# A change to a kernel

A Trainium2 kernel in raw Bass. Each change is traced through the code before it is run; then its result is given, and at the end why.

## The inputs

The reference program's inputs, by name, type and shape:

~~~text
L0_attn_x: float32 [8, 512, 128]
L0_attn_ln_g: float32 [128]
L0_attn_ln_b: float32 [128]
L0_attn_Wq: float32 [128, 128]
L0_attn_bq: float32 [128]
L0_attn_Wk: float32 [128, 128]
L0_attn_bk: float32 [128]
L0_attn_Wv: float32 [128, 128]
L0_attn_bv: float32 [128]
L0_attn_Wp: float32 [128, 128]
L0_attn_Wo: float32 [128, 128]
L0_attn_bo: float32 [128]
L0_attn_u_bias: float32 [16, 8]
L0_attn_v_bias: float32 [16, 8]
L0_ffn_rW: float32 [128, 8]
L0_ffn_rb: float32 [8]
L0_ffn_W1: float32 [8, 128, 512]
L0_ffn_b1: float32 [8, 512]
L0_ffn_W2: float32 [8, 512, 128]
L0_ffn_b2: float32 [8, 128]
L0_ffn_sW1: float32 [2, 128, 512]
L0_ffn_sb1: float32 [2, 512]
L0_ffn_sW2: float32 [2, 512, 128]
L0_ffn_sb2: float32 [2, 128]
L0_c: float32 [8, 128]
L0_wmod: float32 [128, 768]
L1_attn_Wq: float32 [128, 128]
L1_attn_Wk: float32 [128, 128]
L1_attn_Wv: float32 [128, 128]
L1_attn_Wo: float32 [128, 128]
L1_attn_lq1: float32 [8]
L1_attn_lk1: float32 [8]
L1_attn_lq2: float32 [8]
L1_attn_lk2: float32 [8]
L1_ffn_router_w: float32 [8, 128]
L1_ffn_router_b: float32 [8]
L1_ffn_w1: float32 [8, 128, 512]
L1_ffn_b1: float32 [8, 512]
L1_ffn_w2: float32 [8, 512, 128]
L1_ffn_b2: float32 [8, 128]
L1_ffn_gamma: float32 [128]
L1_ffn_beta: float32 [128]
L1_c: float32 [8, 128]
L1_wmod: float32 [128, 768]
~~~

## The kernel

This version passes the check below. Parts that the changes do not touch are left out, as marked.

~~~python
import math
from contextlib import ExitStack
import concourse.bass as bass
from concourse import mybir
F32 = mybir.dt.float32
BF16 = mybir.dt.bfloat16
ALU = mybir.AluOpType
ACT = mybir.ActivationFunctionType
AX_X = mybir.AxisListType.X
P = 128
B = 8
S = 512
D = 128
NB = S // P
HG = 4
GH = 4
DH = 8
NG = B * HG
PARTS = 6
KC = PARTS * DH
KM = 96
# ... lines 22 to 26 left out
HC = HID // P
NE = 8
NSH = 2
AW = S + 2
SCALE = DH ** -0.5
# ... lines 32 to 38 left out
def build(nc, a, out):
    with ExitStack() as ctx:
        def sb(name, shape, dt=F32, scope=ctx):
            return scope.enter_context(nc.sbuf_tensor(name, shape, dt))
        def sem(name):
            return ctx.enter_context(nc.semaphore(name))
# ... lines 45 to 63 left out
        identb = sb("identb", [P, P], BF16)
        masks = sb("masks", [P, 4 * P + 1], BF16)
        mask_t_low, mask_low, mask_up = masks[:, 0:P], masks[:, 2 * P:3 * P], masks[:, 3 * P:4 * P + 1]
# ... lines 67 to 103 left out
        out_bank = ctx.enter_context(nc.psum_tensor("outsum", [P, S], F32))
        bank = [pairs[i // 2][:, (i % 2) * S:(i % 2 + 1) * S] for i in range(6)] + [turn_bank, out_bank]
# ... lines 106 to 153 left out
        def setup_v(v):
# ... lines 155 to 220 left out
            src = wpt
            for i in range(3):
# ... lines 223 to 227 left out
                src = wp_rest
# ... lines 229 to 231 left out
        def setup_a(act):
            act.wait_ge(load_const, 16 * len(const_loads))
            nc.scalar.activation(silu_a[:, :], ct[:, :, :].rearrange("p l b -> p (l b)"), ACT.Exp,
                                 scale=-1.0).then_inc(setup_act, 1)
# ... lines 236 to 238 left out
        def setup_t(pe):
            pe.wait_ge(load_const, 16 * len(const_loads))
            pe.wait_ge(setup_dve, sat(S_DVE, "silu"))
            for layer in range(2):
                for m in range(6):
                    c0 = (layer * 6 + m) * B
                    mm = nc.tensor.matmul(bank[0][:, c0:c0 + B], wmod[:, layer, m * P:(m + 1) * P],
# ... lines 246 to 282 left out
        def load_q_stack(sp, dst, src, done):
            row = 0
            for part, copies in Q_RUNS:
                sp.dma_start(dst[row:row + copies * DH].rearrange("k h n -> k (h n)"),
                             src[part].unsqueeze(0).broadcast_to([copies, DH, GH * S])).then_inc(done, 16)
                row += copies * DH
        def load_k_stack(sp, dst, src, done):
            row = 0
            for run in K_RUNS:
                sp.dma_start(dst[row:row + run * DH].rearrange("k h n -> k (h n)"),
                             src[0:run].rearrange("i d n -> (i d) n")).then_inc(done, 16)
# ... lines 294 to 300 left out
            def at(self, value):
                return value + self.credit
# ... lines 303 to 306 left out
            def at(self, step, b):
                return self.credit * (b + 1) + self.steps.index(step) + 1
        class Layernorm:
# ... lines 310 to 314 left out
            def mean(self, src, pe_steps):
                nc.tensor.matmul(self.stat[:, :], mean_w[:, :], src[:, :], start=True, stop=True).then_inc(pe_steps.sem, 1)
# ... lines 317 to 327 left out
            def exp(self, act, tag, b, act_steps):
                act.wait_ge(act_steps.sem, act_steps.at(f"{tag}_log", b))
                nc.scalar.activation(self.rstd[:, :], self.log_var[:, :], ACT.Exp, scale=-0.5).then_inc(act_steps.sem, 1)
# ... lines 331 to 333 left out
            def center(self, v, tag, b, src, pe_steps, dve_steps):
                v.wait_ge(pe_steps.sem, pe_steps.at(f"{tag}_mean", b))
                nc.vector.tensor_tensor(self.centered[:, :], src[:, :], self.stat[:, :], ALU.subtract).then_inc(dve_steps.sem, 1)
            def norm(self, v, tag, b, act_steps, dve_steps):
                v.wait_ge(act_steps.sem, act_steps.at(f"{tag}_rstd", b))
                nc.vector.tensor_tensor(self.normed[:, :], self.centered[:, :], self.rstd[:, :], ALU.mult).then_inc(dve_steps.sem, 1)
            def affine(self, v, tag, b, dst, mul, add, dve_steps):
                v.wait_ge(dve_steps.sem, dve_steps.at(f"{tag}_norm", b))
                nc.vector.tensor_scalar(dst[:, :], self.normed[:, :], mul, add, ALU.mult, ALU.add).then_inc(dve_steps.sem, 1)
        ln0 = Layernorm("ln0_", bank[6])
        ln1 = Layernorm("ln1_", bank[7])
        def split_part(queue, eng, i, src, parts, remainder, steps, tag, b):
            if i:
                src = remainder
                queue.wait_ge(steps.sem, steps.at(f"{tag}_r{i}", b))
            eng.tensor_tensor(parts[i][:, :], src[:, :], ones_col[:, :].broadcast_to([P, S]), ALU.mult).then_inc(steps.sem, 1)
            if i < 2:
                queue.wait_ge(steps.sem, steps.at(f"{tag}_{i + 1}", b))
                eng.tensor_tensor(remainder[:, :], src[:, :], parts[i][:, :], ALU.subtract).then_inc(steps.sem, 1)
# ... lines 353 to 432 left out
        def proj_v(v):
# ... lines 434 to 444 left out
            def biases(b):
                v.wait_ge(p2_pe.sem, p2_pe.at("q", b))
                ve.tensor_scalar(qu[:, :], bank[0][:, :], qu_bias[:, :], SCALE, ALU.add, ALU.mult).then_inc(p2_dve.sem, 1)
                v.wait_ge(p2_pool.sem, p2_pool.at("qv_3", b - 1))
                ve.tensor_scalar(qv[:, :], bank[0][:, :], qv_bias[:, :], SCALE, ALU.add, ALU.mult).then_inc(p2_dve.sem, 1)
# ... lines 450 to 453 left out
                ve.tensor_tensor(edge_prod[:, 0:S - 1], qu[:, 0:S - 1], kt[:, 1:S], ALU.mult).then_inc(p2_dve.sem, 1)
# ... lines 455 to 495 left out
        def proj_pool(g):
            def split_weights(e, count):
# ... lines 498 to 501 left out
                for i, (hi_e, lo_e, whole_e) in enumerate((up_parts, down_parts)):
                    nc.gpsimd.tensor_tensor(hi_e, whole_e, ones, ALU.mult).then_inc(weight_parts.sem, 1)
# ... lines 504 to 515 left out
        def proj_a(act):
            def values(b):
                act.wait_ge(v_stored.sem, v_stored.at(32 * b))
                act.wait_ge(p2_pe.sem, p2_pe.at("v_t", b))
                nc.scalar.activation(vt[:, :], bank[2][:, :], ACT.Identity, bias=col["bv"]).then_inc(p2_act.sem, 1)
                act.wait_ge(p2_pe.sem, p2_pe.at("v_x", b))
                for t in range(NB):
                    last = nc.scalar.copy(vx[:, :, t, :, 0:DH],
                                          bank[3][:, t * P:(t + 1) * P].rearrange("p (g h d) -> p g h d", g=HG, h=GH))
                last.then_inc(p2_act.sem, 1)
            def edges(b):
                act.wait_ge(edge_stored.sem, edge_stored.at(16 * b))
                act.wait_ge(p2_pe.sem, p2_pe.at("edge", b))
                nc.scalar.copy(edge[:, 0:S - 1], bank[5][:, 0:S - 1]).then_inc(p2_act.sem, 1)
# ... lines 530 to 552 left out
        def proj_t(pe):
            def turn(b):
                pe.wait_ge(x_loaded.sem, x_loaded.at(16 * (b + 1)))
                pe.wait_ge(p0_dve.sem, p0_dve.at("x_t", b - 1))
                for t in range(NB):
                    mm = nc.tensor.transpose(bank[4][:, t * P:(t + 1) * P], x_tok[:, t, :], ident[:, :])
                mm.then_inc(p0_pe.sem, 1)
# ... lines 560 to 570 left out
            def project_v(b):
                pe.wait_ge(p2_act.sem, p2_act.at("v_x", b - 1))
                nc.tensor.matmul(bank[2][:, :], w0[:, 2 * P:3 * P], xn[:, :], start=True, stop=True).then_inc(p2_pe.sem, 1)
                for t in range(NB):
                    nc.tensor.matmul(bank[3][:, t * P:(t + 1) * P], xn[:, t * P:(t + 1) * P], w0[:, 3 * P:4 * P],
                                     start=True, stop=False)
                    mm = nc.tensor.matmul(bank[3][:, t * P:(t + 1) * P], ones_row[:, :], rows[:, 0:P],
                                          start=False, stop=True)
                mm.then_inc(p2_pe.sem, 1)
# ... lines 580 to 607 left out
        def layer0_heads():
# ... lines 609 to 613 left out
            RING = 21
# ... lines 615 to 637 left out
            def first(g):
# ... lines 639 to 687 left out
            def pair_free(pe, g, idx, rotates):
                at, group = idx - 3, g
                while True:
                    if at < 0:
                        at, group = at + RING, group - 1
# ... lines 693 to 696 left out
                if kind == "score":
                    pe.wait_ge(exp_done.sem, exp_done.at(UNITS0 * group + n + 1))
                else:
                    pe.wait_ge(rot_used.sem, rot_used.at(2 * (GH * (group + 1) + n) + 2))
            def pe_rotate(pe, n, r, par, h, pair):
                if h == 0:
                    pe.wait_ge(pos_loaded[par].sem, pos_loaded[par].at(2 * LOAD_DMAS * (r + 1)))
                for k in range(2):
                    mm = nc.tensor.matmul(pair[:, k * S:(k + 1) * S], wps[par][:, h, k * P:(k + 1) * P], qvs[par][:, h, :],
                                          start=True, stop=True)
                mm.then_inc(rot_ready.sem, 1)
            def turn_block(g, s, jb):
                ib, h = s // GH, s % GH
# ... lines 710 to 713 left out
            def pe_unit(pe, g, r, par, s, rotates):
                ib, h = s // GH, s % GH
                i0 = ib * P
# ... lines 717 to 750 left out
                nc.tensor.matmul(up_ap, lo_up, pe_hi[:, i0:S], start=False, stop=False, skip_group_check=True)
                nc.tensor.matmul(pair[:, S - P:S], identb[:, :], mask_low, start=False, stop=True, skip_group_check=True)
                n_up = P + 1 if ib < NB - 1 else P
                nc.tensor.matmul(pair[:, S:S + n_up], identb[:, :], mask_up[:, 0:n_up], start=False, stop=True,
                                 skip_group_check=True).then_inc(score_ready.sem, 1)
            def pe_turn(pe, g, s):
                pe.wait_ge(diag_added.sem, diag_added.at(UNITS0 * g + s + 1))
                turn_free(pe, g, s)
                for jb in range(NB):
                    mm = turn_block(g, s, jb)
                mm.then_inc(turned.sem, 1)
# ... lines 762 to 764 left out
            def pe_pv(pe, g, r, par, ib):
                pe.wait_ge(kept.sem, kept.at(UNITS0 * g + GH * (ib + 1)))
                if ib == 0:
                    pe.wait_ge(val_loaded[par].sem, val_loaded[par].at(16 * (r + 1)))
                    pe.wait_ge(out_copied.sem, out_copied.at(g))
                for jb in range(NB):
                    for h in range(GH):
                        mm = nc.tensor.matmul(out_bank[32 * h:32 * h + 32, ib * P:(ib + 1) * P], val[par][:, jb, h, :],
                                              prob_t[ib % 2][:, h, jb, :], start=(jb == 0), stop=(jb == NB - 1),
                                              skip_group_check=True)
                mm.then_inc(pv_done.sem, 1)
            def pe_group(pe, g, r, par, nxt):
                for s in range(UNITS0):
# ... lines 778 to 783 left out
                    if s == LAG and not first(g):
# ... lines 785 to 787 left out
            def pe_all(pe):
# ... lines 789 to 794 left out
                with pe.Fori(1, NG // 2 - 1) as r:
# ... lines 796 to 804 left out
            def dve_rotation(v, n, h, pair):
                for k, (dst, table) in enumerate(((rot_c, rot_cos), (rot_s, rot_sin))):
# ... lines 807 to 809 left out
                    nc.vector.tensor_tensor(dst[h % 2][:, :], pair[:, k * S:(k + 1) * S], table[:, :],
                                            ALU.mult).then_inc(rot_used.sem, 1)
            def dve_max(v, g, par, s):
                ib = s // GH
# ... lines 814 to 817 left out
                nc.vector.tensor_reduce(neg_max[par][:, s:s + 1], pair[:, S - (ib + 1) * P:2 * S - ib * P], AX_X,
                                        ALU.max, negate=True).then_inc(max_done.sem, 1)
            def dve_diag(v, g, s):
                i0 = (s // GH) * P
                v.wait_ge(exp_done.sem, exp_done.at(UNITS0 * g + s + 1))
                nc.vector.tensor_tensor(prob[s % 4][:, i0:i0 + P], prob[s % 4][:, i0:i0 + P],
                                        prob[s % 4][:, i0 + P:i0 + 2 * P], ALU.add).then_inc(diag_added.sem, 1)
# ... lines 825 to 828 left out
            def dve_out(v, g):
                v.wait_ge(pv_done.sem, pv_done.at(NB * (g + 1)))
                v.wait_ge(out_stored.sem, out_stored.at(16 * g))
                nc.vector.tensor_copy(out_sb[:, :], out_bank[:, :]).then_inc(out_copied.sem, 1)
            def dve_group(v, g, par, nxt):
                for t in range(UNITS0):
                    if t == NM_SLOT and not first(g):
# ... lines 836 to 841 left out
                    if t == LAG + 1 and not first(g):
# ... lines 843 to 846 left out
            def dve_all(v):
# ... lines 848 to 856 left out
                with v.Fori(1, NG // 2 - 1) as r:
# ... lines 858 to 879 left out
            def pool_group(g, group, nxt):
# ... lines 881 to 883 left out
            def pool_all(g):
# ... lines 885 to 893 left out
                with g.Fori(1, NG // 2 - 1) as r:
# ... lines 895 to 898 left out
            def act_exp(act, g, par, s):
                ib = s // GH
# ... lines 901 to 903 left out
                nc.scalar.activation(prob[s % 4][:, :], pair[:, S - (ib + 1) * P:2 * S - ib * P], ACT.Exp,
                                     bias=neg_max[par][:, s:s + 1]).then_inc(exp_done.sem, 1)
            def act_keep(act, g, s):
                ib, h = s // GH, s % GH
                act.wait_ge(turned.sem, turned.at(UNITS0 * g + s + 1))
                act.wait_ge(pv_done.sem, pv_done.at(NB * g + ib - 1))
                nc.scalar.copy(prob_t[ib % 2][:, h].rearrange("p b n -> p (b n)"), turn_bank[:, :]).then_inc(kept.sem, 1)
# ... lines 911 to 916 left out
            def act_all(act):
                act_group(act, 0, 0)
                act_group(act, 1, 1)
                with act.Fori(1, NG // 2) as r:
# ... lines 921 to 980 left out
        def three_stages(eng, stage1, stage2, both):
            stage1(0)
            both(0, 1, None)
            with eng.Fori(1, B - 1) as b:
# ... lines 985 to 987 left out
        def ffn_sp(sp):
            def loads(b):
# ... lines 990 to 993 left out
                for hg in range(HG):
                    sp.dma_start(negm[32 * hg:32 * hg + 32, :], groups(nm_d, b)[hg].unsqueeze(0).broadcast_to([DH, GH, S])
# ... lines 996 to 1035 left out
            def last(b):
# ... lines 1037 to 1040 left out
            three_stages(sp, stage1, last, both)
            for stored, dmas in ((x2_stored, 16), (v1_stored, 16), (q1_stored, stack_dmas), (k1_stored, stack_dmas)):
                sp.wait_ge(stored.sem, stored.at(dmas * B))
        def ffn_v(v):
            ve = nc.vector
            def merge(b):
                v.wait_ge(merge_loaded.sem, merge_loaded.at(merge_dmas * (b + 1)))
                ve.scalar_tensor_tensor(out=new_max[:, :], in0=negm[:, :], scalar=-1.0, in1=edge_in[:, :],
                                        op0=ALU.mult, op1=ALU.max).then_inc(f1_dve.sem, 1)
                v.wait_ge(f1_dve.sem, f1_dve.at("new_max", b))
                ve.scalar_tensor_tensor(out=arg[:, 0, :], in0=negm[:, :], scalar=-1.0, in1=new_max[:, :],
                                        op0=ALU.mult, op1=ALU.subtract).then_inc(f1_dve.sem, 1)
                ve.tensor_tensor(arg[:, 1, :], edge_in[:, :], new_max[:, :], ALU.subtract).then_inc(f1_dve.sem, 1)
            def merged(b):
                v.wait_ge(f1_act.sem, f1_act.at("w_b", b))
                ve.tensor_tensor(num[:, :], num[:, :], wgt[:, 0, :], ALU.mult).then_inc(f1_dve.sem, 1)
                ve.tensor_tensor(head[:, :], v_next[:, :], wgt[:, 1, :], ALU.mult).then_inc(f1_dve.sem, 1)
# ... lines 1058 to 1062 left out
                ve.tensor_tensor(head[:, :], num[:, :], new_max[:, :], ALU.mult).then_inc(f1_dve.sem, 1)
            def residual1(b):
                v.wait_ge(f1_pe.sem, f1_pe.at("attn", b))
                v.wait_ge(mod0_loaded.sem, mod0_loaded.at(16 * (b + 1)))
                ve.tensor_scalar(new_max[:, :], bank[6][:, :], col["bo"], modv[:, GA:GA + 1], ALU.add,
                                 ALU.mult).then_inc(f1_dve.sem, 1)
# ... lines 1069 to 1073 left out
            def router(b):
# ... lines 1075 to 1077 left out
                ve.tensor_reduce(top[:, :], logits[:, :, :], AX_X, ALU.max).then_inc(f1_dve.sem, 1)
                v.wait_ge(f1_dve.sem, f1_dve.at("top", b))
                ve.tensor_tensor(raw[:, :, :], logits[:, :, :], top[:, :].unsqueeze(2).broadcast_to([P, NB, NE]),
                                 ALU.subtract).then_inc(f1_dve.sem, 1)
                other = logits[:, :, :].unsqueeze(2).broadcast_to([P, NB, NE, NE])
                this = logits[:, :, :].unsqueeze(3).broadcast_to([P, NB, NE, NE])
# ... lines 1084 to 1088 left out
                ve.tensor_tensor(eq_v, eq_v, tie_low[:, :].unsqueeze(1).broadcast_to([P, NB, NE * NE]),
                                 ALU.mult).then_inc(f1_dve.sem, 1)
# ... lines 1091 to 1093 left out
                ve.tensor_reduce(rank[:, :, :], cmp_gt[:, :, :, :], AX_X, ALU.add).then_inc(f1_dve.sem, 1)
# ... lines 1095 to 1098 left out
                ve.tensor_tensor(w_tok[:, :, :], raw[:, :, :], rank[:, :, :], ALU.mult).then_inc(f1_dve.sem, 1)
                v.wait_ge(f1_dve.sem, f1_dve.at("raw", b))
                ve.tensor_reduce(raw_sum[:, :], w_tok[:, :, :], AX_X, ALU.add).then_inc(f1_dve.sem, 1)
# ... lines 1102 to 1104 left out
                ve.tensor_tensor(w_tok[:, :, :], w_tok[:, :, :], top[:, :].unsqueeze(2).broadcast_to([P, NB, NE]),
                                 ALU.mult).then_inc(f1_dve.sem, 1)
# ... lines 1107 to 1128 left out
            def shared(b):
# ... lines 1130 to 1132 left out
                ve.tensor_scalar(moe[:, :], bank[4][:, :], sh_bias[:, :], 1.0 / NSH, ALU.add, ALU.mult).then_inc(f2_dve.sem, 1)
            def weigh(b, i):
# ... lines 1135 to 1138 left out
                ve.tensor_tensor(term[i % 2][:, :], bank[4 + i % 2][:, :], w_all[:, EXPERTS[i], :],
                                 ALU.mult).then_inc(weighted.sem, 1)
            def residual2(b):
                v.wait_ge(summed.sem, summed.at(NE * (b + 1)))
                v.wait_ge(x2_stored.sem, x2_stored.at(16 * b))
                ve.scalar_tensor_tensor(out=x2[:, :], in0=moe[:, :], scalar=mod_kept[:, GB:GB + 1], in1=x1_kept[:, :],
                                        op0=ALU.mult, op1=ALU.add).then_inc(f2_dve.sem, 1)
# ... lines 1146 to 1206 left out
            def last(b):
# ... lines 1208 to 1216 left out
            three_stages(v, stage1, last, both)
        def ffn_pool(g):
            def den_merge(b):
                g.wait_ge(f1_act.sem, f1_act.at("w_b", b))
                nc.gpsimd.tensor_tensor(den[:, :], den[:, :], wgt[:, 0, :], ALU.mult).then_inc(f1_pool.sem, 1)
# ... lines 1222 to 1243 left out
        def ffn_a(act):
            def merge(b):
                for i, name in enumerate(("arg_a", "arg_b")):
                    act.wait_ge(f1_dve.sem, f1_dve.at(name, b))
                    nc.scalar.activation(wgt[:, i, :], arg[:, i, :], ACT.Exp).then_inc(f1_act.sem, 1)
            def router(b):
                act.wait_ge(f1_dve.sem, f1_dve.at("below", b))
                nc.scalar.activation(raw[:, :, :], raw[:, :, :], ACT.Exp).then_inc(f1_act.sem, 1)
# ... lines 1252 to 1259 left out
            def values(b):
                act.wait_ge(f3_pe.sem, f3_pe.at("v_x", b))
                act.wait_ge(v1_stored.sem, v1_stored.at(16 * b))
                for t in range(NB):
                    src = bank[7][:, t * P:(t + 1) * P].rearrange("p (g h d) -> p g h d", g=HG, h=2)
                    for x in range(2):
                        last_copy = nc.scalar.copy(vx1[:, :, t, x:GH:2, 0:2 * DH], src)
                last_copy.then_inc(f3_act.sem, 1)
# ... lines 1268 to 1272 left out
            def both(b, ahead, behind):
                for i in range(NX):
# ... lines 1275 to 1285 left out
                    if i == 6 and behind is not None:
                        values(behind)
                    if i == 8 and ahead is not None:
                        router(ahead)
            def last(b):
                ln1.square(act, "d", b, f3_dve, f3_act)
                ln1.root(act, "d", b, f3_pe, f3_act)
                values(b)
            act.wait_ge(f_init, 3)
            three_stages(act, stage1, last, both)
        def ffn_t(pe):
# ... lines 1297 to 1305 left out
            def down(b, i):
# ... lines 1307 to 1318 left out
                for c in range(HC):
# ... lines 1320 to 1324 left out
                    mm = nc.tensor.matmul(out_ap, w_hi, lo, start=False, stop=(c == HC - 1 and i != 0))
                mm.then_inc(down_done.sem, 1)
# ... lines 1327 to 1332 left out
            def router(b):
                pe.wait_ge(f1_dve.sem, f1_dve.at("c_mod", b))
                for t in range(NB):
                    nc.tensor.matmul(bank[6][:, t * NE:(t + 1) * NE], ht[:, t * P:(t + 1) * P], router_w[:, :],
                                     start=True, stop=False)
                    mm = nc.tensor.matmul(bank[6][:, t * NE:(t + 1) * NE], ones_row[:, :], rows[:, P:P + NE],
                                          start=False, stop=True)
                mm.then_inc(f1_pe.sem, 1)
            def turn_weights(b):
                pe.wait_ge(f1_dve.sem, f1_dve.at("w_tok", b))
                for t in range(NB):
                    mm = nc.tensor.transpose(bank[6][0:NE, t * P:(t + 1) * P], w_tok[:, t, :], ident[:, :])
                mm.then_inc(f1_pe.sem, 1)
# ... lines 1346 to 1355 left out
            def project_v(b):
                pe.wait_ge(f3_dve.sem, f3_dve.at("k", b))
                for t in range(NB):
                    mm = nc.tensor.matmul(bank[7][:, t * P:(t + 1) * P], h2[:, t * P:(t + 1) * P], w1w[:, 2 * P:3 * P],
                                          start=True, stop=True)
                mm.then_inc(f3_pe.sem, 1)
# ... lines 1362 to 1394 left out
                    turn_weights(ahead)
            def last(b):
                mean_d(b)
                ln1.var(pe, "d", b, f3_act, f3_pe)
                project_q(b)
                project_k(b)
                project_v(b)
            three_stages(pe, stage1, last, both)
        H1_BUFS = 4
        EXP_BANKS = 2
        MAX_BANKS = 4
        h1_scope = ExitStack()
        q_h1 = [sb(f"q_h1{i}", [P, GH, S], BF16, h1_scope) for i in range(H1_BUFS)]
        k_h1 = [sb(f"k_h1{i}", [P, GH, S], BF16, h1_scope) for i in range(H1_BUFS)]
        val_h1 = [sb(f"val_h1{i}", [P, NB, GH, 32], F32, h1_scope) for i in range(H1_BUFS)]
        prob_h1 = [sb(f"prob_h1{i}", [P, GH, S], F32, h1_scope) for i in range(2)]
        row_max1 = sb("row_max1", [P, GH, NB], F32, h1_scope)
        max_pad1 = sb("max_pad1", [P, NB, P], BF16, h1_scope)
        neg_max1 = sb("neg_max1", [KM + GH, S], BF16, h1_scope)
        out_sb1 = sb("out_sb1", [P, S], F32, h1_scope)
        h1_scope.close()
        h1_init = sem("h1_init")
        H1_INIT = 1 + H1_BUFS * (2 + GH)
        h1_loaded = [Count(f"h1_loaded{i}") for i in range(H1_BUFS)]
        h1_max_ready = Count("h1_max_ready")
        h1_max_used = Count("h1_max_used")
        h1_padded = Count("h1_padded")
        h1_turned = Count("h1_turned")
        h1_negated = Count("h1_negated")
        h1_neg_max = Count("h1_neg_max")
        h1_exp_ready = Count("h1_exp_ready")
        h1_exp_used = Count("h1_exp_used")
# ... lines 1427 to 1433 stand in the diff
            return g + 1, (k + 1) % H1_BUFS, r + (k + 1) // H1_BUFS
        def h1_sp(sp):
            def load(g, k):
                load_q_stack(sp, q_h1[k], one(qs1_d, g), h1_loaded[k].sem)
                load_k_stack(sp, k_h1[k], one(ks1_d, g), h1_loaded[k].sem)
                sp.dma_start(val_h1[k][:, :, :, :].rearrange("p t h d -> p (t h d)"), one(vx1_d, g)).then_inc(h1_loaded[k].sem, 16)
            def group(g, k, r):
                sp.wait_ge(h1_copied.sem, h1_copied.at(g + 1))
                sp.dma_start(one(o1_d, g), out_sb1[:, :]).then_inc(h1_stored.sem, 16)
                if not isinstance(g, int):
                    sp.wait_ge(h1_pv_done.sem, h1_pv_done.at(NB * (g + 1)))
                    load(g + H1_BUFS, k)
            sp.wait_ge(h1_init, H1_INIT)
            for k in range(H1_BUFS):
                load(k, k)
            with sp.Fori(0, NG // H1_BUFS - 1) as r:
                for k in range(H1_BUFS):
                    group(H1_BUFS * r + k, k, r)
            for k in range(H1_BUFS):
# ... lines 1453 to 1469 stand in the diff
                for ib in range(NB):
# ... lines 1471 to 1488 stand in the diff
                for h in range(GH):
                    mm = nc.tensor.matmul(out_bank[32 * h:32 * h + 32, j0:S], val_h1[k][:, jb, h, :],
                                          prob_h1[jb % 2][:, h, j0:S], start=(jb == 0), stop=(jb == NB - 1),
                                          skip_group_check=True)
                mm.then_inc(h1_pv_done.sem, 1)
# ... lines 1494 to 1514 stand in the diff
            with pe.Fori(1, NG // H1_BUFS - 1) as r:
                for k in range(H1_BUFS):
                    group(H1_BUFS * r + k, k, r)
            r = NG // H1_BUFS - 1
            for k in range(H1_BUFS):
                group(H1_BUFS * r + k, k, r)
# ... lines 1521 to 1556 stand in the diff
                ve.memset(q_h1[k][:, :, :], 0.0).then_inc(h1_init, 1)
                ve.memset(k_h1[k][:, :, :], 0.0).then_inc(h1_init, 1)
            v.wait_ge(h1_init, 1 + 2 * H1_BUFS)
            for k in range(H1_BUFS):
# ... lines 1561 to 1587 stand in the diff
        num2, den2 = [tsb(f"num2_{i}", [P, S]) for i in range(2)], [tsb(f"den2_{i}", [P, S]) for i in range(2)]
        rec2 = [tsb(f"rec2_{i}", [P, S]) for i in range(2)]
        diff, diff_normed, limited = tsb("diff", [P, S]), tsb("diff_normed", [P, S]), tsb("limited", [P, S])
        x3, x3_kept, x3_late, x4 = tsb("x3", [P, S]), tsb("x3_kept", [P, S]), tsb("x3_late", [P, S]), tsb("x4", [P, S])
        modt, modt_out = tsb("modt", [P, 6]), tsb("modt_out", [P, 6])
        h3 = tsb("h3", [P, S])
        act_hid = tsb("act_hid", [P, HC, S])
        ffn_out, final = tsb("ffn_out", [P, S]), tsb("final", [P, S])
        out_tok = tsb("out_tok", [P, NB, D])
        ln2 = Layernorm("ln2_", bank[4], tail_scope)
        tail_scope.close()
        den_loaded, num_loaded = Count("den_loaded"), Count("num_loaded")
        x1_loaded, modt_loaded, modt_out_loaded = Count("x1_loaded"), Count("modt_loaded"), Count("modt_out_loaded")
        out_done = Count("out_done")
        t0_dve = Steps("t0_dve", "r_0", "r_1", "n_0", "n_1", "diff")
        t1_dve = Steps("t1_dve", "o_limit", "o_norm")
        t1_act = Steps("t1_act", "o_square", "o_log", "o_rstd")
        t1_pe = Steps("t1_pe", "o_var")
        t2_dve = Steps("t2_dve", "x3", "e_center", "e_norm", "e_mod")
        t2_act = Steps("t2_act", "e_square", "e_log", "e_rstd")
        t2_pe = Steps("t2_pe", "attn", "e_mean", "e_var")
        t3_dve = Steps("t3_dve", "keep_x3", "y", "f_center")
        t4_dve = Steps("t4_dve", "f_norm", "f_mod", "x4")
        hand_dve = Steps("hand_dve", "x3")
        t3_act = Steps("t3_act", "relu0", "relu1", "relu2", "relu3", "f_square")
        t4_act, t4_pe = Steps("t4_act", "f_log", "f_rstd"), Steps("t4_pe", "f_var")
        t5_act, t5_pe = Steps("t5_act", "out"), Steps("t5_pe", "out")
        t3_pe = Steps("t3_pe", "up0", "up1", "up2", "up3", "down", "f_mean")
        out_v = out.rearrange("b (t p) d -> b p t d", p=P)
        TAIL_STAGES = 6
        def tail_sp(sp):
            def load_sums(b):
                sp.wait_ge(t0_dve.sem, t0_dve.at("diff", b - 1))
# ... lines 1621 to 1636 left out
            def body(merge_of, norm_of, _, expert_of, final_of, out_of):
# ... lines 1638 to 1647 left out
            with sp.Fori(TAIL_STAGES - 1, B) as t:
# ... lines 1649 to 1652 left out
        def tail_v(v):
# ... lines 1654 to 1657 left out
            def merge(b):
                v.wait_ge(num_loaded.sem, num_loaded.at(32 * (b + 1)))
                v.wait_ge(t0_dve.sem, t0_dve.at("r_0", b))
                ve.scalar_tensor_tensor(out=num2[0][:, :], in0=num2[0][:, :], scalar=lam_cols[:, 0:1],
                                        in1=rec2[0][:, :], op0=ALU.mult, op1=ALU.mult).then_inc(t0_dve.sem, 1)
                v.wait_ge(t0_dve.sem, t0_dve.at("r_1", b))
                ve.tensor_tensor(num2[1][:, :], num2[1][:, :], rec2[1][:, :], ALU.mult).then_inc(t0_dve.sem, 1)
                v.wait_ge(t0_dve.sem, t0_dve.at("n_1", b))
                v.wait_ge(t1_dve.sem, t1_dve.at("o_norm", b - 1))
                ve.scalar_tensor_tensor(out=diff[:, :], in0=num2[1][:, :], scalar=lam_cols[:, 1:2], in1=num2[0][:, :],
                                        op0=ALU.mult, op1=ALU.add).then_inc(t0_dve.sem, 1)
            def diff_norm(b):
                v.wait_ge(t1_act.sem, t1_act.at("o_rstd", b))
                ve.scalar_tensor_tensor(out=limited[:, :], in0=bank[4][:, :], scalar=lam_cols[:, 2:3],
                                        in1=ln2.rstd[:, :], op0=ALU.is_lt, op1=ALU.mult).then_inc(t1_dve.sem, 1)
                v.wait_ge(t1_dve.sem, t1_dve.at("o_limit", b))
                v.wait_ge(t2_pe.sem, t2_pe.at("attn", b - 1))
                ve.scalar_tensor_tensor(out=diff_normed[:, :], in0=diff[:, :], scalar=1.0 - LAMBDA_INIT,
                                        in1=limited[:, :], op0=ALU.mult, op1=ALU.mult).then_inc(t1_dve.sem, 1)
            def residual3(b):
# ... lines 1678 to 1681 left out
                ve.scalar_tensor_tensor(out=x3[:, :], in0=bank[6][:, :], scalar=modt[:, GA:GA + 1], in1=xt[:, :],
                                        op0=ALU.mult, op1=ALU.add).then_inc(t2_dve.sem, 1)
# ... lines 1684 to 1698 left out
            def residual4(b):
# ... lines 1700 to 1703 left out
                ve.scalar_tensor_tensor(out=x4[:, :], in0=final[:, :], scalar=modt_out[:, GB:GB + 1],
                                        in1=x3_late[:, :], op0=ALU.mult, op1=ALU.add).then_inc(t4_dve.sem, 1)
# ... lines 1706 to 1709 left out
            def body(merge_of, norm_of, project_of, expert_of, final_of, _):
# ... lines 1711 to 1736 left out
            with v.Fori(TAIL_STAGES - 1, B) as t:
# ... lines 1738 to 1740 left out
        def tail_a(act):
# ... lines 1742 to 1745 left out
            def output(b):
                act.wait_ge(t5_pe.sem, t5_pe.at("out", b))
                act.wait_ge(out_done.sem, out_done.at(16 * b))
                nc.scalar.copy(out_tok[:, :, :].rearrange("p t d -> p (t d)"), bank[5][:, :]).then_inc(t5_act.sem, 1)
            def body(_, norm_of, project_of, expert_of, final_of, out_of):
# ... lines 1751 to 1779 left out
            with act.Fori(TAIL_STAGES - 1, B) as t:
# ... lines 1781 to 1783 left out
        def tail_t(pe):
# ... lines 1785 to 1797 left out
            def down(b):
                pe.wait_ge(t4_act.sem, t4_act.at("f_log", b - 1))
                for c in range(HC):
                    pe.wait_ge(t3_act.sem, t3_act.at(f"relu{c}", b))
                    mm = nc.tensor.matmul(bank[7][:, :], down1_w[:, c, :], act_hid[:, c, :], start=(c == 0),
                                          stop=(c == HC - 1))
                mm.then_inc(t3_pe.sem, 1)
            def turn(b):
                pe.wait_ge(t4_dve.sem, t4_dve.at("x4", b))
                pe.wait_ge(t5_act.sem, t5_act.at("out", b - 1))
                for t in range(NB):
                    mm = nc.tensor.transpose(bank[5][:, t * P:(t + 1) * P], x4[:, t * P:(t + 1) * P], ident[:, :])
                mm.then_inc(t5_pe.sem, 1)
            def body(_, norm_of, project_of, expert_of, final_of, out_of):
# ... lines 1812 to 1835 left out
            with pe.Fori(TAIL_STAGES - 1, B) as t:
# ... lines 1837 to 1839 left out
        h0 = layer0_heads()
        @block.sync
        def _(sp):
# ... lines 1843 to 1846 left out
            h0[0](sp)
# ... lines 1848 to 1854 left out
        def _(pe):
# ... lines 1856 to 1859 left out
            h0[1](pe)
# ... lines 1861 to 1867 left out
        def _(v):
# ... lines 1869 to 1872 left out
            h0[2](v)
# ... lines 1874 to 1880 left out
        def _(g):
# ... lines 1882 to 1885 left out
            h0[3](g)
# ... lines 1887 to 1891 left out
        def _(act):
# ... lines 1893 to 1896 left out
            h0[4](act)
# ... lines 1898 to 1900 left out
            h1_a(act)
            barrier(act, 4)
            tail_a(act)
def shape_constants():
# ... lines 1905 to 1920 left out
    group, head = i // 32, i % GH
    e = np.arange(NE)
    return {
        "c_ident": np.eye(P, dtype=f32), "c_masks": masks.astype(f32),
        "c_mean": np.full((P, P), 1.0 / D, f32),
        "c_headones": ((group[:, None] == group) & (head[:, None] == head)).astype(f32),
# ... lines 1927 to 1974 left out
~~~

## The check

Each version is built for the chip and then run in the instruction-level simulator with its race detector on. The run must end, and the outputs must be finite and agree with the reference within bounds. A version can fail by a data race, a semaphore race, a deadlock, NaN or inf, wrong values, a read of memory that it has not written, or a refusal by the build. The simulator fills memory that was never written with NaN and refuses most reads of bytes that still belong to an earlier tile.

## Change 1, to the kernel above

~~~diff
--- before.py
+++ after.py
@@ -1427,7 +1427,10 @@
         h1_pv_done = Count("h1_pv_done")
         h1_copied = Count("h1_copied")
         h1_stored = Count("h1_stored")
-        UNITS = NB * GH
+        MAX_ITEMS = [(0, 0, 4), (1, 0, 2), (1, 2, 2)] + [(ib, h, 1) for ib in (2, 3) for h in range(GH)]
+        EXP_ITEMS = [(jb, h, 1) for jb in (0, 1) for h in range(GH)] + [(2, 0, 2), (2, 2, 2), (3, 0, 4)]
+        NM, NU = len(MAX_ITEMS), len(EXP_ITEMS)
+        UP_TO = [1 + max(u for u, item in enumerate(EXP_ITEMS) if item[0] == jb) for jb in range(NB)]
         def following(g, k, r):
             if isinstance(g, int) and g + 1 >= NG:
                 return None
@@ -1453,17 +1456,18 @@
                 group(NG - H1_BUFS + k, k, NG // H1_BUFS - 1)
             sp.wait_ge(h1_stored.sem, h1_stored.at(16 * NG))
         def h1_t(pe):
-            def max_unit(n, k, r, m):
-                h, ib = m // NB, m % NB
-                dst = bank[EXP_BANKS + m % MAX_BANKS]
+            def max_item(n, k, r, m):
+                ib, h0, heads = MAX_ITEMS[m]
+                i0, w = ib * P, (ib + 1) * P
+                dst = bank[EXP_BANKS + (NM * k + m) % MAX_BANKS][:, 0:heads * w].rearrange("p (h n) -> p h n", h=heads)
                 if m == 0:
                     pe.wait_ge(h1_loaded[k].sem, h1_loaded[k].at((2 * LOAD_DMAS + 16) * (r + 1)))
-                pe.wait_ge(h1_max_used.sem, h1_max_used.at(UNITS * n + m - MAX_BANKS + 1))
-                i0, w = ib * P, (ib + 1) * P
-                nc.tensor.matmul(dst[:, 0:w], q_h1[k][0:KM, h, i0:w], k_h1[k][0:KM, h, 0:w], start=True, stop=False,
-                                 skip_group_check=True)
-                nc.tensor.matmul(dst[:, i0:w], identb[:, :], mask_low, start=False, stop=True,
-                                 skip_group_check=True).then_inc(h1_max_ready.sem, 1)
+                pe.wait_ge(h1_max_used.sem, h1_max_used.at(NM * n + m - MAX_BANKS + 1))
+                for x in range(heads):
+                    nc.tensor.matmul(dst[:, x, :], q_h1[k][0:KM, h0 + x, i0:w], k_h1[k][0:KM, h0 + x, 0:w],
+                                     start=True, stop=False, skip_group_check=True)
+                nc.tensor.matmul(dst[:, :, i0:w], identb[:, :], mask_low.unsqueeze(1).broadcast_to([P, heads, P]),
+                                 start=False, stop=True, skip_group_check=True).then_inc(h1_max_ready.sem, 1)
             def turn_maxima(n):
                 pe.wait_ge(h1_padded.sem, h1_padded.at(n + 1))
                 pe.wait_ge(h1_negated.sem, h1_negated.at(n))
@@ -1471,18 +1475,21 @@
                     mm = nc.tensor.matmul(bank[6][:, ib * P:(ib + 1) * P], max_pad1[:, ib, :], identb[:, :],
                                           start=True, stop=True)
                 mm.then_inc(h1_turned.sem, 1)
-            def exp_unit(g, k, u):
-                jb, h = u // GH, u % GH
-                dst, j0 = bank[u % EXP_BANKS], (u // GH) * P
+            def exp_item(g, k, u):
+                jb, h0, heads = EXP_ITEMS[u]
+                j0 = jb * P
+                w = S - j0
+                dst = bank[(NU * k + u) % EXP_BANKS][:, 0:heads * w].rearrange("p (h n) -> p h n", h=heads)
                 if u == 0:
                     pe.wait_ge(h1_neg_max.sem, h1_neg_max.at(g + 1))
-                pe.wait_ge(h1_exp_used.sem, h1_exp_used.at(UNITS * g + u - EXP_BANKS + 1))
-                nc.tensor.matmul(dst[:, j0:S], k_h1[k][:, h, j0:j0 + P], q_h1[k][:, h, j0:S], start=True, stop=False,
-                                 skip_group_check=True)
-                nc.tensor.matmul(dst[:, j0:j0 + P], identb[:, :], mask_t_low, start=False, stop=True,
-                                 skip_group_check=True).then_inc(h1_exp_ready.sem, 1)
+                pe.wait_ge(h1_exp_used.sem, h1_exp_used.at(NU * g + u - EXP_BANKS + 1))
+                for x in range(heads):
+                    nc.tensor.matmul(dst[:, x, :], k_h1[k][:, h0 + x, j0:j0 + P], q_h1[k][:, h0 + x, j0:S],
+                                     start=True, stop=False, skip_group_check=True)
+                nc.tensor.matmul(dst[:, :, 0:P], identb[:, :], mask_t_low.unsqueeze(1).broadcast_to([P, heads, P]),
+                                 start=False, stop=True, skip_group_check=True).then_inc(h1_exp_ready.sem, 1)
             def values(g, k, jb):
-                pe.wait_ge(h1_exp_used.sem, h1_exp_used.at(UNITS * g + GH * (jb + 1)))
+                pe.wait_ge(h1_exp_used.sem, h1_exp_used.at(NU * g + UP_TO[jb]))
                 if jb == 0:
                     pe.wait_ge(h1_copied.sem, h1_copied.at(g))
                 j0 = jb * P
@@ -1494,21 +1501,22 @@
             def group(g, k, r, first=False):
                 ahead = following(g, k, r)
                 m = 0
-                for s in range(UNITS):
+                for s in range(NU):
                     if ahead is not None:
-                        for _ in range(min(2 - s % 2, UNITS - m)):
-                            max_unit(*ahead, m)
+                        for _ in range(min(2 if s < 4 else 1, NM - m)):
+                            max_item(*ahead, m)
                             m += 1
-                    exp_unit(g, k, s)
+                    exp_item(g, k, s)
                     if s == 1 and not first:
                         values(g - 1, (k - 1) % H1_BUFS, NB - 1)
-                    if s % GH == 1 and s > GH:
-                        values(g, k, s // GH - 1)
-                    if s == 11 and ahead is not None:
+                    for jb in range(NB - 1):
+                        if s == UP_TO[jb] + (1 if jb < 2 else 0):
+                            values(g, k, jb)
+                    if s == 9 and ahead is not None:
                         turn_maxima(ahead[0])
             pe.wait_ge(h1_init, H1_INIT)
-            for m in range(UNITS):
-                max_unit(0, 0, 0, m)
+            for m in range(NM):
+                max_item(0, 0, 0, m)
             turn_maxima(0)
             for k in range(H1_BUFS):
                 group(k, k, 0, first=(k == 0))
@@ -1521,36 +1529,24 @@
             values(NG - 1, H1_BUFS - 1, NB - 1)
         def h1_v(v):
             ve = nc.vector
-            def row_maxima(n, h):
-                for ib in range(NB):
-                    m = h * NB + ib
-                    v.wait_ge(h1_max_ready.sem, h1_max_ready.at(UNITS * n + m + 1))
-                    ve.tensor_reduce(row_max1[:, h, ib:ib + 1], bank[EXP_BANKS + m % MAX_BANKS][:, 0:(ib + 1) * P], AX_X,
-                                     ALU.max).then_inc(h1_max_used.sem, 1)
+            def row_maxima(n, k):
+                for m, (ib, h0, heads) in enumerate(MAX_ITEMS):
+                    w = (ib + 1) * P
+                    v.wait_ge(h1_max_ready.sem, h1_max_ready.at(NM * n + m + 1))
+                    src = bank[EXP_BANKS + (NM * k + m) % MAX_BANKS][:, 0:heads * w].rearrange("p (h n) -> p h n", h=heads)
+                    ve.tensor_reduce(row_max1[:, h0:h0 + heads, ib], src, AX_X, ALU.max, negate=True
+                                     ).then_inc(h1_max_used.sem, 1)
             def negatives(n, k):
-                v.wait_ge(h1_max_used.sem, h1_max_used.at(UNITS * (n + 1)))
+                v.wait_ge(h1_max_used.sem, h1_max_used.at(NM * (n + 1)))
                 ve.tensor_copy(max_pad1[:, :, KM:KM + GH].rearrange("p t h -> p h t"), row_max1[:, :, :]).then_inc(h1_padded.sem, 1)
-                v.wait_ge(h1_turned.sem, h1_turned.at(n + 1))
-                v.wait_ge(h1_neg_max.sem, h1_neg_max.at(n))
-                ve.tensor_scalar(neg_max1[KM:KM + GH, :], bank[6][KM:KM + GH, :], -1.0, None,
-                                 ALU.mult).then_inc(h1_negated.sem, 1)
                 v.wait_ge(h1_negated.sem, h1_negated.at(n + 1))
-                v.wait_ge(h1_exp_ready.sem, h1_exp_ready.at(UNITS * (n - 1) + 1))
+                v.wait_ge(h1_exp_ready.sem, h1_exp_ready.at(NU * (n - 1) + 1))
                 ve.tensor_copy(q_h1[k][KM:KM + GH, :, :], neg_max1[KM:KM + GH, :].unsqueeze(1).broadcast_to([GH, GH, S])
                                ).then_inc(h1_neg_max.sem, 1)
-            def sums(g):
-                v.wait_ge(h1_pv_done.sem, h1_pv_done.at(NB * (g + 1)))
-                v.wait_ge(h1_stored.sem, h1_stored.at(16 * g))
-                ve.tensor_copy(out_sb1[:, :], out_bank[:, :]).then_inc(h1_copied.sem, 1)
-            def group(g, k, r, first=False):
+            def group(g, k, r):
                 ahead = following(g, k, r)
                 if ahead is not None:
-                    row_maxima(ahead[0], 0)
-                if not first:
-                    sums(g - 1)
-                if ahead is not None:
-                    for h in range(1, GH):
-                        row_maxima(ahead[0], h)
+                    row_maxima(ahead[0], ahead[1])
                     negatives(ahead[0], ahead[1])
             ve.memset(max_pad1[:, :, :], 0.0).then_inc(h1_init, 1)
             for k in range(H1_BUFS):
@@ -1561,27 +1557,50 @@
                 for h in range(GH):
                     ve.tensor_copy(k_h1[k][KM:KM + GH, h, :],
                                    identb[KM:KM + GH, KM + h:KM + h + 1].broadcast_to([GH, S])).then_inc(h1_init, 1)
-            for h in range(GH):
-                row_maxima(0, h)
+            row_maxima(0, 0)
             negatives(0, 0)
             for k in range(H1_BUFS):
-                group(k, k, 0, first=(k == 0))
+                group(k, k, 0)
             with v.Fori(1, NG // H1_BUFS - 1) as r:
                 for k in range(H1_BUFS):
                     group(H1_BUFS * r + k, k, r)
             r = NG // H1_BUFS - 1
             for k in range(H1_BUFS):
                 group(H1_BUFS * r + k, k, r)
+        def h1_a(act):
+            def exp_item(g, k, u):
+                jb, h0, heads = EXP_ITEMS[u]
+                w = S - jb * P
+                if h0 == 0:
+                    act.wait_ge(h1_pv_done.sem, h1_pv_done.at(NB * g + jb - 1))
+                act.wait_ge(h1_exp_ready.sem, h1_exp_ready.at(NU * g + u + 1))
+                nc.scalar.activation(prob_h1[jb % 2][:, h0:h0 + heads, jb * P:S],
+                                     bank[(NU * k + u) % EXP_BANKS][:, 0:heads * w].rearrange("p (h n) -> p h n", h=heads),
+                                     ACT.Exp, scale=SCALE).then_inc(h1_exp_used.sem, 1)
+            def sums(g):
+                act.wait_ge(h1_pv_done.sem, h1_pv_done.at(NB * (g + 1)))
+                act.wait_ge(h1_stored.sem, h1_stored.at(16 * g))
+                nc.scalar.copy(out_sb1[:, :], out_bank[:, :]).then_inc(h1_copied.sem, 1)
+            def negated(n):
+                act.wait_ge(h1_turned.sem, h1_turned.at(n + 1))
+                act.wait_ge(h1_neg_max.sem, h1_neg_max.at(n))
+                nc.scalar.copy(neg_max1[KM:KM + GH, :], bank[6][KM:KM + GH, :]).then_inc(h1_negated.sem, 1)
+            def group(g, k, first=False, last=False):
+                for u in range(NU):
+                    exp_item(g, k, u)
+                    if u == 2 and not first:
+                        sums(g - 1)
+                    if u == NU - 2 and not last:
+                        negated(g + 1)
+            negated(0)
+            for k in range(H1_BUFS):
+                group(k, k, first=(k == 0))
+            with act.Fori(1, NG // H1_BUFS - 1) as r:
+                for k in range(H1_BUFS):
+                    group(H1_BUFS * r + k, k)
+            for k in range(H1_BUFS):
+                group(NG - H1_BUFS + k, k, last=(k == H1_BUFS - 1))
             sums(NG - 1)
-        def h1_a(act):
-            with act.Fori(0, NG) as g:
-                for u in range(UNITS):
-                    jb, h = u // GH, u % GH
-                    if h == 0:
-                        act.wait_ge(h1_pv_done.sem, h1_pv_done.at(NB * g + jb - 1))
-                    act.wait_ge(h1_exp_ready.sem, h1_exp_ready.at(UNITS * g + u + 1))
-                    nc.scalar.activation(prob_h1[jb % 2][:, h, jb * P:S], bank[u % EXP_BANKS][:, jb * P:S], ACT.Exp,
-                                         scale=SCALE).then_inc(h1_exp_used.sem, 1)
         tail_scope = ExitStack()
         def tsb(name, shape, dt=F32):
             return sb(name, shape, dt, tail_scope)
~~~

### Trace

1. The hunks in order.
- Hunk 1: replaces `UNITS` with `MAX_ITEMS`, `EXP_ITEMS`, `NM`, `NU` and `UP_TO`.
- Hunk 2: `max_item` puts one to four heads into one of banks 2 to 5, on `h1_max_used` and `h1_max_ready`.
- Hunk 3: `exp_item` does the same in banks 0 and 1, on `h1_exp_used` and `h1_exp_ready`; `values` waits on `UP_TO`.
- Hunk 4: a new interleaving in the PE `group`, with 11 trips.
- Hunk 5: Vector's `row_maxima` uses `negate=True`; the negation out of bank 6 and `sums` leave Vector.
- Hunk 6: `h1_a` is rewritten; ScalarE takes `sums` and `negated`, touching `out_sb1`, `neg_max1`, `h1_copied` and `h1_negated`.

2. Tables. `MAX_ITEMS` has 1 + 2 + 8 = 11 entries, of widths 4·128, 2·256, 2·256, 4 times 384 and 4 times 512 columns. `EXP_ITEMS` has 8 + 2 + 1 = 11 entries: jb 0 is 512 wide, jb 1 is 384, the jb 2 pairs are 2·256 and jb 3 is 4·128. No item passes 512 fp32, one bank. `UP_TO` is [4, 8, 10, 11]. All four heads of every block are covered once in both tables.

3. Ring indices. The bank is `EXP_BANKS + (NM * k + m) % MAX_BANKS`, while the wait counts `NM * n + m - MAX_BANKS + 1`. With n = 4r + k, 11n = 44r + 11k, and 44 is divisible by 4 and by 2, so k gives the same slot as n in both rings. For n = 1, m = 0: bank 2 + 11 % 4 = 5, and the wait is for 8 reads; the previous owner of that slot is global item 7, the eighth. This closes, and the exp ring does likewise with two banks.

4. Contents of a merged max bank. The lines are `for x in range(heads):` with `start=True, stop=False`, then one matmul over `dst[:, :, i0:w]` with `start=False, stop=True`. Do the scores of the first heads survive until the mask is added? Take m = 0: ib 0, heads 4, w 128, in bank 2, with M = 128, so all four quadrants are written.
- x = 0 clears the bank's bits, writes columns 0:128 and sets their bits.
- x = 1 has `start=True` again. The Trainium skill's PSUM page states that `first_mm` clears the written bits of the whole 2 KiB bank on the quadrants written, whichever columns the matmul writes. The bits of 0:128 are now clear; the data stays.
- x = 2 clears 128:256, and x = 3 clears 256:384. Only 384:512 holds set bits.
- The mask matmul with `start=False` meets clear bits on 0:384 and overwrites there; it adds only on 384:512.
Heads 0, 1 and 2 therefore hold the bare mask in place of score plus mask. `skip_group_check=True` does not alter the flags.

5. The other merged max items. For (1, 0, 2), x = 1 clears the bits of head 0. The mask goes to columns 128:256 of each head, so head 0 loses its diagonal block while its columns 0:128 keep the score data. For (1, 2, 2), head 2 loses the same block. The single-head items issue one start and then the mask, so they are right.

6. The exp items. jb 0 and 1 are single heads and right. For (2, 0, 2), head 0's diagonal columns 0:128 are replaced by `mask_t_low`; for (2, 2, 2), head 2's. For (3, 0, 4), heads 0 to 2 are replaced entirely, as w is 128. Could the wrong maximum cancel out in a later division? A maximum shift common to a row can cancel, so step 4 alone might leave the quotient right. The exp items are different: both the scores and the negative maxima from rows KM:KM+GH are lost in these blocks. An unmasked entry becomes the mask's value for kept entries in place of score − max. Other key blocks of the same query row keep their true terms, so the ratio changes. Query rows 256 to 511 of the affected heads get wrong attention weights in every group.

7. Does that give NaN or inf instead? The masks are bf16 constants whose building lines are left out; the passing kernel feeds them to the same exp. The replaced entries are the mask alone, thus bounded above if kept entries are zero. With a wrong maximum in ib 0 or 1, exp(SCALE·(score − wrong max)) overflows fp32 only past about 88. SCALE is 8^-0.5, so a raw difference of about 250 would be needed; nothing printed suggests it, though the data's size is not shown.

8. PE order and deadlock. Max items are issued two per trip for s 0 to 3 and one for s 4 to 6: 11 in all. `turn_maxima` at s = 9 waits for `h1_padded`, which needs all 11 reduces; these precede it. ScalarE calls `negated` after exp item 9, and PE issues item 9 before the turn. Item 10 needs `h1_exp_used` at 11g + 9, which items 0 to 8 give. Item 10 on ScalarE waits for `h1_pv_done` at NB·g + 2, and values jb 0 and 1 are issued at s = 5 and 9. Values jb 2 at s = 10 need ten uses. No cycle appears.

9. Moved sums. ScalarE at u = 2 waits for `NB * (g - 1 + 1)` completions; PE issues values(g−1, 3) at s = 1, ahead of item 2. PE's next write of `out_bank`, values(g, 0) at s = 5, waits for `h1_copied.at(g)`. `h1_stored` guards `out_sb1`. Ordered.

10. Moved negation. `nc.scalar.copy(neg_max1[KM:KM + GH, :], bank[6][KM:KM + GH, :])` waits for `h1_turned` and for `h1_neg_max.at(n)`, so the earlier Vector read is finished. The next turn waits for `h1_negated.at(n)` before overwriting bank 6. Vector waits for `h1_negated.at(n + 1)` before reading, and that implies that the pad copy finished, so `row_max1` and `max_pad1` may be reused. The sign now comes from `negate=True`, so the removed multiplication is replaced.

11. Operand legality. Scalar and Vector read PSUM with three-dimensional fp32 patterns; the mask broadcast steps only free dimensions after dim 0. Output `dst[:, :, i0:w]` is a strided write within one bank. `row_max1[:, h0:h0 + heads, ib]` is a strided SBUF output. Nothing here is refused by a stated rule.

12. Weighing. The synchronization holds. The repeated `start=True` within one bank, followed by a shared `start=False` mask, loses scores on every schedule, first in max item 0 and decisively in exp items 8 to 10. The forecast is finite but wrong outputs; overflow is a lesser possibility.

Verdict before the run: it gives wrong values (chance of passing: 8 in 100).

### Result

The version produced NaN or inf.

~~~text
NonfiniteError: dt.float32@pair0_set:[[1024, 128], [1, 512]]_acted has 9 nonfinite elements, 0.01373291015625%
~~~

## Trying a fix

Step 4 found the fault; step 7 underrated its overflow. The message's `pair0_set`, 128 rows of 512 at step 1024, fits an exp over `bank[0]`; 9 of 65536 is 0.0137 percent. Repair: keep `start=True` only at `x == 0`, so scores survive until the shared mask.

~~~diff
--- before.py
+++ after.py
@@ -1466,5 +1466,5 @@
                 for x in range(heads):
                     nc.tensor.matmul(dst[:, x, :], q_h1[k][0:KM, h0 + x, i0:w], k_h1[k][0:KM, h0 + x, 0:w],
-                                     start=True, stop=False, skip_group_check=True)
+                                     start=(x == 0), stop=False, skip_group_check=True)
                 nc.tensor.matmul(dst[:, :, i0:w], identb[:, :], mask_low.unsqueeze(1).broadcast_to([P, heads, P]),
                                  start=False, stop=True, skip_group_check=True).then_inc(h1_max_ready.sem, 1)
@@ -1486,5 +1486,5 @@
                 for x in range(heads):
                     nc.tensor.matmul(dst[:, x, :], k_h1[k][:, h0 + x, j0:j0 + P], q_h1[k][:, h0 + x, j0:S],
-                                     start=True, stop=False, skip_group_check=True)
+                                     start=(x == 0), stop=False, skip_group_check=True)
                 nc.tensor.matmul(dst[:, :, 0:P], identb[:, :], mask_t_low.unsqueeze(1).broadcast_to([P, heads, P]),
                                  start=False, stop=True, skip_group_check=True).then_inc(h1_exp_ready.sem, 1)
~~~

The first head clears the bits of the whole bank on all four quadrants. Later heads use disjoint columns, meet clear bits, overwrite and set them, so the mask adds everywhere. Single-head items are unchanged, and no count or semaphore moves. The remaining risk is a second fault hidden by the early stop, such as a race in the moved ScalarE work, though steps 8 to 10 hold on a recount. A pass is likely. Chance of passing: 90 in 100.

The patched version passed the check.

The pass bears out the cause. The patch cures the fault, adds no wait, and gives up no part of the change: each item still has one shared mask matmul. The two edits ran only together, so the run does not show which item overflowed or what each edit does alone, and the patched version was not run on a chip. The printed lines show no further place to mend.

## Why change 1 failed

Rule, from the PSUM page of the Trainium skill: a starting matmul clears the written bits of its whole bank on the quadrants it writes, and a non-starting matmul overwrites where the bit is clear. Before the change, `max_unit` and `exp_unit` put one head in a bank and masked it before that bank's next start. A chip would be harmed too: the page says it raises no error for this.

The trace in hindsight. Steps 4 to 6 reached the cause; step 7 misjudged its first effect. It said of a raw difference of about 250 that "nothing printed suggests it", and step 12 called overflow "a lesser possibility". The size of the scores was assumed small without any bound.

Step 6 is right that "A maximum shift common to a row can cancel", but this holds only while the exponentials stay finite. `ACT.Exp, scale=SCALE` on ScalarE runs before any quotient, and it relies on the maximum from `row_maxima` to bound its argument. That protection is gone for query rows 0 to 127 of heads 0 to 2, where the lost block is the entire row. In block 1, heads 0 and 2 lose their diagonal block too.

The score size is not printed, so nothing printed ranks inf below finite wrong values.

Step 6 does overstate its range: "Query rows 256 to 511 of the affected heads" is true of heads 0 and 2 only. Head 1 is the last head started in item (2, 0, 2) and keeps its scores there, so its exp items lose scores only in query rows 384 to 511, through item (3, 0, 4). Steps 4, 5 and 8 to 10, which decide the case, hold on recount.

To carry over. When several matmul groups are merged into disjoint columns of one PSUM bank on the same quadrants, and a later non-starting matmul is to add to all of them, check that no matmul there after the first starts, because each later start makes that addition overwrite the earlier groups' columns. If the lost values feed a softmax maximum, treat overflow in the exponential as a likely first symptom unless the score size is bounded.
